# A change to a kernel

A Trainium2 kernel in raw Bass. Each change is traced through the code before it is run; then its result is given, and at the end why.

## The kernel

This version passes the check below. Parts that the changes do not touch are left out, as marked.

~~~python
import math
from contextlib import ExitStack
import concourse.bass as bass
from concourse import mybir
F32 = mybir.dt.float32
F32R = mybir.dt.float32r
I32 = mybir.dt.int32
ALU = mybir.AluOpType
ACT = mybir.ActivationFunctionType
AX = mybir.AxisListType
P = 128
EPS_LN = 1e-5
# ... lines 13 to 17 left out
def kernel_body(nc, tokens, Wqg, Wkv, Wout, gate_kernel, gate_bias,
                               w_gate, w_up, w_down, sw_gate, sw_up, sw_down, out):
    B, N, D = tokens.shape
    E, _, M = w_gate.shape
    T = N // P
    DV = 64
    H = Wout.shape[0] // DV
    DK = Wqg.shape[1] // H - DV
    NP = H // 2
    EC = E // 2
    FC = EC + 1
    NG = 4
    EG = E // NG
    TOP_K = 4
    HK = H * DK
    HV = H * DV
    SLOTS = NP
    assert D == P and T == 2 and DK == 16 and 2 * M == P and 2 * DV == P and H == E == 16 and FC == 9
    SKIP = ("-", "skip", 0)
    FILL = [
        [("F", "lg", 0), ("P", "v", 3), ("D", "y2", 0), ("N", "ones", 0)],
        [("N", "nT", 0), ("D", "y2", 1), ("P", "g", 0)],
        [("F", "gu", 0), ("F", "gu", 1), ("P", "g", 1), ("F", "gu", 2)],
        [("F", "gu", 3), ("F", "cD", 0), ("P", "g", 2), ("O", "rT", 0), ("F", "gu", 4)],
        [("O", "rB", 0), ("O", "rB", 1), ("F", "gu", 5), ("O", "rB", 2), ("L", "xT", 0), ("O", "rB", 3), ("P", "g", 3)],
        [("O", "y", 0), ("O", "y", 1), ("L", "qk", 0)],
        [("F", "gu", 6), ("L", "qk", 1), ("L", "v", 0), ("F", "gu", 7)],
        [("L", "v", 1), ("F", "gu", 8), ("O", "x2T", 0), ("L", "v", 2), SKIP, SKIP],
    ]
# ... lines 47 to 60 stand in the diff
        return ENDS.get(s, FILL)
    def order(s):
        return [job for slot in fill(s) for job in slot]
    assert all(len(plan) == SLOTS and sum(len(slot) for slot in plan) % 4 == 0 for plan in (FILL, *ENDS.values()))
    OFFSET = {"L": 2, "P": 1, "N": 1, "A": 0, "O": -1, "F": -2, "D": -3}
# ... lines 66 to 71 stand in the diff
        on = {k for k, d in OFFSET.items() if k != "N" and 0 <= s + d < B}
        return on | {"N"} if on & {"P", "O"} else on
    FIRST_STEP, LAST_STEP = -2, B + 2
    with ExitStack() as ctx:
        def sb(name, shape, dt=F32):
            return ctx.enter_context(nc.sbuf_tensor(name, shape, dt))
        def sem(name):
            return ctx.enter_context(nc.semaphore(name))
# ... lines 80 to 82 left out
        weg = [sb(f"weg_{k}", [P, FC * P], F32R) for k in ("hi", "lo")]
        weu = [sb(f"weu_{k}", [P, FC * P], F32R) for k in ("hi", "lo")]
        wout = sb("wout", [P, NP, D])
        wdown = sb("wdown", [P, FC, D])
# ... lines 87 to 92 left out
        sel = sb("sel", [P, NP, P], F32R)
        lower = sb("lower", [P, NG, NG])
        big = sb("big", [P, 4 * NP * N])
        a2 = big[:, 0:NP * N].rearrange("p (c n) -> p c n", n=N)
        heads3 = [big[:, m * NP * N:(m + 1) * NP * N].rearrange("p (c n) -> p c n", n=N) for m in (1, 2, 3)]
        raw_experts = 4 * NP * N - 2 * FC * P
        assert 2 * (HK + HV) <= 2 * NP * N <= raw_experts
        x_in = [sb(f"x_in{q}", [P, T, D]) for q in range(2)]
        x_res = [sb(f"x_res{q}", [P, T, D]) for q in range(2)]
        xn = sb("xn", [P, T, D])
# ... lines 103 to 105 left out
        qkt = [sb(f"qkt{q}", [P, 2, NP, N], F32R) for q in range(2)]
        qk_rows = [nc.dram_tensor(f"qk_rows{q}", [2 * 2 * NP * 2 * DK, N], F32, kind="Internal").ap() for q in range(2)]
# ... lines 108 to 113 left out
        selraw = sq[:, 0:NP * P].rearrange("p (c n) -> p c n", n=P)
        comb_rows, ctr, cb = sb("comb_rows", [P, T, E]), sb("ctr", [E, N]), sb("cb", [P, NP, N])
        c_rows = nc.dram_tensor("c_rows", [2, NP * N], F32, kind="Internal").ap()
        x1 = [sb(f"x1_{q}", [P, T, D]) for q in range(2)]
        n2row = sb("n2row", [P, N])
        xn2 = sb("xn2", [P, T, D])
        x2t = xn2[:].rearrange("p t d -> p (t d)")
# ... lines 121 to 126 stand in the diff
        minus_half = sb("minus_half", [P, 1])
        var1, rstd1 = sb("var1", [P, T]), sb("rstd1", [P, T])
        var2, rstd2 = sb("var2", [P, T]), sb("rstd2", [P, T])
        NS = T * H
        ss, half_m = sb("norms_m", [P, NS + T * H]), sb("norms_t", [P, NS + T * H])
        ssv = ss[:, 0:NS].rearrange("p (t h) -> p t h", t=T)
# ... lines 133 to 144 left out
        ps_s = [ctx.enter_context(nc.psum_tensor(f"ps_s{k}", [P, 512], F32)) for k in range(2)]
        ps_a = ctx.enter_context(nc.psum_tensor("ps_a", [P, 512], F32))
        ps_d = ctx.enter_context(nc.psum_tensor("ps_d", [P, 512], F32))
        ps_f = [ctx.enter_context(nc.psum_tensor(f"ps_f{k}", [P, 512], F32)) for k in range(4)]
        def scratch(at, shape):
            n = math.prod(shape)
            flat = ps_d[:, at:at + n]
# ... lines 152 to 163 left out
        bank = {}
        def place_banks(s):
            bank.clear()
            bank.update({job[1:]: ps_f[n % 4] for n, job in enumerate(order(s)) if job != SKIP})
        x_loaded, x_back = ([sem(f"{name}{q}") for q in range(2)] for name in ("x_loaded", "x_back"))
        w_loaded = [sem(f"w_loaded{k}") for k in range(4)]
        c_loaded = sem("c_loaded")
        out_stored = sem("out_stored")
        consts_pool, consts_dve = sem("consts_pool"), sem("consts_dve")
        w_hi, w_lo = sem("w_hi"), sem("w_lo")
        done = {k: sem(f"{k}_done") for k in JOBS}
        read = {k: sem(f"{k}_read") for k in JOBS}
        scores_done, values_done = sem("scores_done"), sem("values_done")
        relu_done, probs_done = sem("relu_done"), sem("probs_done")
        a2_done, aw_done = sem("a2_done"), sem("aw_done")
        ln1_ready, xh_ready, rstd1_ready, rstd2_ready = sem("ln1_ready"), sem("xh_ready"), sem("rstd1_ready"), sem("rstd2_ready")
        qk_squared = sem("qk_squared")
        qk_stored, qk_loaded = [sem(f"qk_stored{q}") for q in range(2)], [sem(f"qk_loaded{q}") for q in range(2)]
        sums_done, vs_ready, v_normed = sem("sums_done"), sem("vs_ready"), sem("v_normed")
        gate_ready = sem("gate_ready")
        n_ready, tanh_n, r_ready = sem("n_ready"), sem("tanh_n"), sem("r_ready")
# ... lines 185 to 190 stand in the diff
        block = ctx.enter_context(nc.Block())
        def run_flat(step):
            for s in range(FIRST_STEP, LAST_STEP + 1):
                place_banks(s)
                step(s, s % 2, stages(s), s)
        def wait(eng, semaphore, value):
            if not isinstance(value, int) or value > 0:
                eng.wait_ge(semaphore, value)
        def broadcast(ap, shape, at):
            return ap.unsqueeze(at).broadcast_to(shape)
# ... lines 201 to 204 left out
        def _(sp):
# ... lines 206 to 208 left out
            sp.dma_start(big[:, 0:HK + HV], Wqg).then_inc(w_loaded[0], 16)
            sp.dma_start(big[:, HK + HV:2 * (HK + HV)], Wkv).then_inc(w_loaded[3], 16)
            load_x(1, 1)
            base = raw_experts
            for w, sw in ((w_gate, sw_gate), (w_up, sw_up)):
                k = 1 if w is w_gate else 2
                sp.dma_start(big[:, base:base + E * M].rearrange("p (e m) -> p e m", m=M),
                             w.rearrange("e h m -> h e m")).then_inc(w_loaded[k], 16)
                sp.dma_start(big[:, base + E * M:base + FC * P], sw).then_inc(w_loaded[k], 16)
                base += FC * P
            sp.dma_start(wout[:], Wout.rearrange("(c p) n -> p c n", p=P)).then_inc(c_loaded, 16)
            sp.dma_start(wdown[:, 0:EC, :], w_down.rearrange("(c e) m h -> (e m) c h", e=2)).then_inc(c_loaded, 16)
            sp.dma_start(wdown[:, EC, :], sw_down).then_inc(c_loaded, 16)
            sp.dma_start(wroute[:], gate_kernel).then_inc(c_loaded, 16)
            sp.dma_start(bias[:], gate_bias.rearrange("(a e) -> a e", a=1).broadcast_to([P, E])).then_inc(c_loaded, 16)
            def store_qk(b, q):
                wait(sp, qk_loaded[q], (b - q) * (QK_LOADS // 2))
# ... lines 226 to 228 left out
            def load_qk(q):
                rows = qk_rows[q].rearrange("(l a k e d) n -> l a e d k n", l=2, a=2, e=2, d=DK)
                both = qk_rows[q].rearrange("(l m e d) n -> l e d m n", l=2, e=2, d=DK)
                for e in range(2):
                    for slot in range(4):
                        at = 64 * e + DK * slot
# ... lines 235 to 241 left out
            def spread_combine(b):
                sp.wait_ge(read["cD"], b + 1)
                wait(sp, c_spread, 32 * b)
                sp.dma_start(c_rows.rearrange("e (c n) -> (e c) n", n=N), ctr[:]).then_inc(c_stored, 16)
                sp.wait_ge(c_stored, 16 * b + 16)
                wait(sp, it_scaled, 4 * b)
                for e in range(2):
                    sp.dma_start(cb[64 * e:64 * e + 64, :, :].rearrange("p c n -> p (c n)"),
                                 c_rows[e:e + 1, :].broadcast_to([64, NP * N])).then_inc(c_spread, 16)
            def step(s, q, on, at):
                if "D" in on:
                    sp.wait_ge(read["y2"], (s - 2) * 2)
                    sp.dma_start(out[s - 3].rearrange("(t p) d -> p t d", p=P), o_sb[:])\
                      .then_inc(out_stored, 16)
                if "A" in on:
                    wait(sp, read["y"], 2 * (s - 1))
# ... lines 258 to 260 left out
                if "L" in on:
# ... lines 262 to 265 left out
                    sp.wait_ge(read["qk"], 2 * b + 2)
                    store_qk(b, q)
                    sp.wait_ge(qk_stored[q], (b - q) * 8 + 16)
                    wait(sp, scores_done, 16 * (b - 1))
# ... lines 270 to 272 left out
            sp.wait_ge(out_stored, 16 * B)
        @block.gpsimd
        def _(pool):
# ... lines 276 to 284 left out
            def tables():
                built(pool.memset(selraw, 0.0))
                for part in range(2):
                    view = selraw.rearrange("k c (e m) -> k c e m", e=2)
                    built(pool.affine_select(out=view, in_=view, compare_op=ALU.not_equal, fill=1.0, base=-H * part,
                                             pattern=[[-2, NP], [-1, 2], [0, DV]], channel_multiplier=1))
# ... lines 291 to 295 left out
                built(pool.affine_select(out=view, in_=view, compare_op=ALU.not_equal, fill=1.0, base=-8,
                                         pattern=[[-32, 4], [-1, 8]], channel_multiplier=1))
                built(pool.memset(head16[:], 1.0))
                built(pool.affine_select(out=head16[:], in_=head16[:], compare_op=ALU.is_ge, fill=0.0, base=8 * DK,
                                         pattern=[[-DK, 32]], channel_multiplier=1))
                built(pool.affine_select(out=head16[:], in_=head16[:], compare_op=ALU.is_ge, fill=0.0, base=DK - 1 - 8 * DK,
# ... lines 302 to 307 stand in the diff
                for t in ts:
                    view = v[b % 3][:, t, half * 512:(half + 1) * 512].rearrange("p (h d) -> p h d", d=DV)
                    scale = vs[:, t, half * NP:(half + 1) * NP]
                    pool.tensor_tensor(view, view, broadcast(scale, [P, NP, DV], 2), ALU.mult).then_inc(v_normed, 1)
            def step(s, q, on, at):
                for k in range(SLOTS):
                    if "A" in on:
                        for h in (2 * k, 2 * k + 1):
                            wait(pool, values_done, 8 * s + (h - 4) // 2 + 1)
                            pool.wait_ge(relu_done, 16 * s + h + 1)
                            pool.tensor_tensor(p[h % 4][:], r[h % 2][:], r[h % 2][:], ALU.mult).then_inc(probs_done, 1)
                    if k == 1 and "L" in on:
                        pool.wait_ge(ch_l, 3 * (s + 3))
                        root(rstd1, var1, rstd1_ready)
                    if k == 1 and at == FIRST_STEP:
                        tables()
                    if "P" in on and k == 4:
                        scale_values(s + 1, 0, (0, 1))
                    if "A" in on and k in (0, 1):
                        scale_values(s, 1, (k,))
                    if k == 6 and "O" in on:
                        pool.wait_ge(ch_n, 3 * s)
                        root(rstd2, var2, rstd2_ready)
                    if "F" in on and at < B and k in (5, 6, 7):
                        b = s - 2
                        for j in ((0, 1), (2,), (3,))[k - 5]:
                            pool.wait_ge(read["gu"], FC * b + 2 * j + 2)
# ... lines 335 to 340 stand in the diff
            pe.wait_ge(consts_pool, 3)
            weights = {"qk": 2, "v": 3, "g": 4, "gu": 6, "lg": 7, "y": 7, "y2": 7}
            def three(dst, stat, mov):
                pe.matmul(dst, stat[0], mov[0], start=True, stop=False)
                pe.matmul(dst, stat[0], mov[1], start=False, stop=False)
                return pe.matmul(dst, stat[1], mov[0], start=False, stop=True)
            def filler(stage, kind, j, s, q, on, at):
                b = s + OFFSET[stage]
                ps = bank[(kind, j)]
                pb = 1 - q
                xb = q if stage == "L" else pb
                if at < 3 and kind in weights:
                    pe.wait_ge(w_lo, weights[kind])
                tok = [slice(t * P, (t + 1) * P) for t in range(T)]
                if kind == "xT":
                    pe.wait_ge(ln1_ready, b + 1)
                    for t in range(T):
                        last = pe.transpose(ps[:, tok[t]], xn[:, t, :], ident[:])
                elif kind == "qk":
                    if j == 0:
                        pe.wait_ge(xh_ready, b + 1)
                        pe.wait_ge(read["xT"], b + 1)
                    for c in range(2):
                        cols = slice(j * HK + c * P, j * HK + (c + 1) * P)
                        last = three(ps[:, c * N:(c + 1) * N], (wqk[0][:, cols], wqk[1][:, cols]), (xh[xb][:], xl[xb][:]))
                elif kind == "v":
                    half = slice((j % 2) * 512, (j % 2 + 1) * 512)
                    last = three(ps[:, :], (xh[xb][:, tok[j // 2]], xl[xb][:, tok[j // 2]]), (wv[0][:, half], wv[1][:, half]))
                elif kind == "g":
                    for c in range(2):
                        cols = slice((2 * j + c) * P, (2 * j + c + 1) * P)
                        last = three(ps[:, c * N:(c + 1) * N], (wg[0][:, cols], wg[1][:, cols]), (xh[xb][:], xl[xb][:]))
                elif kind == "ones":
# ... lines 374 to 378 left out
                    if "P" in on:
                        pe.wait_ge(qk_squared, 2 * (s + 1) + 2)
                        sums.append([(head16[:], qk_sq[:, c // 2, c % 2, :]) for c in range(4)])
                    for i, tiles in enumerate(sums):
                        for c, (which, squared) in enumerate(tiles):
                            last = pe.matmul(ps[32 * c:32 * c + 32, 0:N], which, squared,
                                             start=(i == 0), stop=(i == len(sums) - 1))
                elif kind == "nT":
                    pe.wait_ge(read["ones"], b + 1)
                    for t in range(T):
                        last = pe.matmul(ps[:, t * 3 * H:(t + 1) * 3 * H], n2row[:, tok[t]], pick[:],
                                         start=True, stop=True)
                elif kind in ("rT", "cT"):
                    pe.wait_ge(r_ready if kind == "rT" else c_ready, b + 1)
                    src = rs if kind == "rT" else cs
                    for t in range(T):
                        last = pe.transpose(ps[0:2 * H, tok[t]], src[:, t, :, :].rearrange("p a h -> p (a h)"), ident[:])
                elif kind == "cD":
                    pe.wait_ge(c_ready, b + 1)
                    for t in range(T):
                        last = pe.transpose(ps[0:E, tok[t]], comb_rows[:, t, :], ident[:])
                elif kind in ("rB", "cB"):
                    ready, spread = (read["rT"], rt) if kind == "rB" else (read["cT"], ct)
                    if j == 0:
                        pe.wait_ge(ready, nth(kind, b) + 1)
# ... lines 404 to 411 stand in the diff
                    pe.wait_ge(ln2_ready, b + 1)
                    for t in range(T):
                        last = pe.transpose(ps[:, tok[t]], xn2[:, t, :], ident[:])
                elif kind == "lg":
                    pe.wait_ge(x2h_ready, b + 1)
                    for t in range(T):
                        last = pe.matmul(ps[:, t * E:(t + 1) * E], x2t[:, tok[t]], wroute[:], start=True, stop=True)
# ... lines 419 to 438 stand in the diff
                    if m < 0:
                        d -= 1
                        m += len(order(at + d))
                    stage, kind, j = order(at + d)[m]
                    if stage in stages(at + d):
                        break
                    if at + d < FIRST_STEP:
                        return
                    m -= 4
                wait(pe, read[kind], nth(kind, s + d + OFFSET[stage]) * JOBS[kind] + j + 1)
            def scores(b, q, k):
                if k == 0:
                    pe.wait_ge(qk_loaded[q], (b - q) * (QK_LOADS // 2) + QK_LOADS)
                for t in range(T):
                    for e in range(2):
                        if t == 0:
                            wait(pe, relu_done, 16 * b + 2 * k + e - 1)
                        rows = slice(64 * e, 64 * e + 64)
                        last = pe.matmul(ps_s[e][:, t * N:(t + 1) * N],
                                         qkt[q][rows, 1, k, t * P:(t + 1) * P], qkt[q][rows, 0, k, :],
                                         start=True, stop=True)
                        if t == T - 1:
                            last.then_inc(scores_done, 1)
            def step(s, q, on, at):
                if at == FIRST_STEP + 1:
                    pe.wait_ge(consts_pool, 12)
                    pe.wait_ge(consts_dve, 3)
# ... lines 466 to 472 stand in the diff
                    if k < SLOTS - 1:
                        if "A" in on:
                            scores(s, q, k + 1)
                    elif "A" in stages(at + 1):
                        scores(s + 1, 1 - q, 0)
                    if "A" in on:
                        wait(pe, aw_done, 8 * s + k)
                        if k in (0, 4):
                            pe.wait_ge(v_normed, 4 * s + (2 if k == 0 else 4))
                        for t in range(T):
                            for e in range(2):
# ... lines 484 to 486 left out
                                last = pe.matmul(ps_a[64 * e:64 * e + 64, 0:N],
                                                 v[s % 3][:, t, h * DV:(h + 1) * DV], p[h % 4][:, t * N:(t + 1) * N],
                                                 start=(t == 0), stop=(t == T - 1))
                        last.then_inc(values_done, 1)
            run_flat(step)
        @block.scalar
        def _(act):
            act.wait_ge(consts_pool, 1)
            act.activation(carrier2[:], minus_half[0:1, 0:1], ACT.Silu)
            act.wait_ge(w_loaded[0], 16)
            gq = big[:, 0:HK + HV].rearrange("p (h c) -> p h c", h=H)
            kv = big[:, HK + HV:2 * (HK + HV)].rearrange("p (h c) -> p h c", h=H)
# ... lines 499 to 501 left out
            act.activation(heads(wqk[0][:, 0:HK], DK), gq[:, :, 0:DK], ACT.Copy).then_inc(w_hi, 1)
            act.wait_ge(w_loaded[3], 16)
            act.activation(heads(wqk[0][:, HK:2 * HK], DK), kv[:, :, 0:DK], ACT.Copy).then_inc(w_hi, 1)
            def value_weights():
                act.activation(heads(wv[0][:], DV), kv[:, :, DK:], ACT.Copy).then_inc(w_hi, 1)
                act.activation(heads(wg[0][:], DV), gq[:, :, DK:], ACT.Copy).then_inc(w_hi, 1)
                act.wait_ge(consts_dve, 3)
            def expert_weights():
                act.wait_ge(w_loaded[1], 32)
                act.activation(weg[0][:], big[:, base:base + FC * P], ACT.Copy).then_inc(w_hi, 1)
                act.wait_ge(w_loaded[2], 32)
                act.activation(weu[0][:], big[:, base + FC * P:base + 2 * FC * P], ACT.Copy).then_inc(w_hi, 1)
            def gates(j, s, q):
                b = s + 1
                dst = heads3[b % 3][:, 2 * j:2 * j + 2, :]
                act.wait_ge(read["g"], 4 * b + j + 1)
                act.activation(dst, dst, ACT.Tanh).then_inc(gate_ready, 1)
            def evacuate(stage, kind, j, s, q):
                b = s + OFFSET[stage]
                pq = 1 - q
                ps = bank[(kind, j)]
                count = nth(kind, b) * JOBS[kind] + j + 1
                if kind == "xT":
                    wait(act, done["g"], 4 * (b - 1))
                    act.wait_ge(done[kind], count)
                    act.activation(xh[q][:], ps[:, 0:N], ACT.Copy).then_inc(xh_ready, 1)
                elif kind == "qk":
                    wait(act, qk_stored[pq], (b - pq) * 8 + 8)
                    act.wait_ge(done[kind], count)
                    whole = ps[:].rearrange("p (c n) -> p c n", n=N)
                    act.activation(qk_parts[:, 0, j, :, :], whole, ACT.Copy)
                    wait(act, done["ones"], b)
                    act.activation(qk_sq[:, j, :, :], whole, ACT.Square).then_inc(qk_squared, 1)
                elif kind == "v":
                    if j == 0:
                        wait(act, values_done, 8 * (b - 2))
                    act.wait_ge(done[kind], count)
                    act.activation(v[b % 3][:, j // 2, (j % 2) * 512:(j % 2 + 1) * 512], ps[:], ACT.Copy)
                    wait(act, sums_done, 4 * b + j - 1)
                    act.activation(squares_at(j), ps[:], ACT.Square).then_inc(read[kind], 1)
                elif kind == "g":
                    if j == 0:
                        wait(act, done["y"], 2 * (b - 2))
                    act.wait_ge(done[kind], count)
                    dst = heads3[b % 3][:, 2 * j:2 * j + 2, :]
                    act.activation(dst, ps[:].rearrange("p (c n) -> p c n", n=N), ACT.Silu).then_inc(read[kind], 1)
                elif kind == "ones":
                    act.wait_ge(done[kind], count)
                    act.activation(n2row[:], ps[:, 0:N], ACT.Copy).then_inc(read[kind], 1)
                elif kind in ("rT", "cT"):
                    spread, uses = (rt, "rB") if kind == "rT" else (ct, "cB")
                    wait(act, done[uses], 4 * nth(uses, b))
                    act.wait_ge(done[kind], count)
                    act.activation(spread[0:2 * H, :], ps[0:2 * H, 0:N], ACT.Copy).then_inc(read[kind], 1)
                elif kind == "cD":
                    wait(act, c_stored, 16 * b)
                    act.wait_ge(done[kind], count)
                    act.activation(ctr[:], ps[0:E, 0:N], ACT.Copy).then_inc(read[kind], 1)
                elif kind == "x2T":
                    wait(act, done["gu"], FC * b)
                    act.wait_ge(done[kind], count)
                    act.activation(x2t, ps[:, 0:N], ACT.Copy)
                    act.activation(x2h[:], ps[:, 0:N], ACT.Copy).then_inc(x2h_ready, 1)
                elif kind == "lg":
# ... lines 566 to 575 stand in the diff
                        for h in (2 * k, 2 * k + 1):
                            wait(act, probs_done, 16 * s + h - 1)
                            act.wait_ge(scores_done, 16 * s + h + 1)
                            act.activation(r[h % 2][:], ps_s[h % 2][:], ACT.Relu).then_inc(relu_done, 1)
                    if ("A" in on and k > 0) or ("O" in on and k == 0):
                        pair, b = (k - 1, s) if k > 0 else (NP - 1, s - 1)
                        if pair == 0:
                            wait(act, done["ones"], s + 2)
                            if at == 0:
                                act.wait_ge(w_lo, 4)
                        act.wait_ge(values_done, 8 * b + pair + 1)
                        act.activation(a2[:, pair, :], ps_a[:, 0:N], ACT.Square).then_inc(a2_done, 1)
                    if at == -1 and k == 4:
                        expert_weights()
                    for stage, kind, j in fill(at)[k]:
                        if stage in on:
# ... lines 592 to 598 stand in the diff
                        if kind == "g" and stage in on:
                            gates(j, s, q)
            run_flat(step)
        @block.vector
        def _(dve):
            class Chain:
                def __init__(self, semaphore, per, b):
                    self.semaphore, self.per, self.b, self.n = semaphore, per, b, 0
                def __call__(self, ins, apart=False):
                    self.n += 1
                    assert self.n <= self.per
# ... lines 610 to 613 left out
                def end(self):
                    assert self.n == self.per, self.n
            def seed(link):
                m, y = ss[:], roots
                link(dve.tensor_single_scalar(y.bitcast(I32), m.bitcast(I32), 1, ALU.logical_shift_right))
                link(dve.tensor_scalar(y.bitcast(I32), y.bitcast(I32), -1.0, RSQRT_MAGIC, ALU.mult, ALU.add))
            def newton(link):
                m, y, t = ss[:], roots, half_m[:]
                link(dve.tensor_tensor(t, m, y, ALU.mult))
                link(dve.scalar_tensor_tensor(out=t, in0=t, scalar=-0.5, in1=y, op0=ALU.mult, op1=ALU.mult))
                link(dve.scalar_tensor_tensor(out=y, in0=t, scalar=1.5, in1=y, op0=ALU.add, op1=ALU.mult))
            NORM_OPS, P_OPS, O_OPS, F_OPS = 11, 2, 4, 17
            def row_stats(link, x, st, mv, var):
                for t in range(T):
                    last = dve.bn_stats(st[:, t, :], x[:, t, :])
                link(last, apart=True)
                for t in range(T):
                    last = dve.bn_aggr(mv[:, t, :], st[:, t, :])
# ... lines 632 to 634 left out
            def normed_rows(which, x, mv, rstd, dst, ready):
# ... lines 636 to 639 left out
                for t in range(T):
                    last = dve.scalar_tensor_tensor(out=dst[:, t, :], in0=x[:, t, :], scalar=mv[:, t, 0:1],
                                                    in1=seen[:, t:t + 1].broadcast_to([P, D]),
                                                    op0=ALU.subtract, op1=ALU.mult)
                last.then_inc(ready, 1)
# ... lines 645 to 658 left out
            for g in range(1, NG):
                last = dve.memset(lower[:, g, 0:g], 1.0)
# ... lines 661 to 684 left out
            def low_parts(j, b):
                dve.wait_ge(qk_squared, 2 * b + j + 1)
                dve.tensor_tensor(qk_parts[:, 1, j, :, :], bank[("qk", j)][:].rearrange("p (c n) -> p c n", n=N),
                                  qk_parts[:, 0, j, :, :].bitcast(F32), ALU.subtract).then_inc(read["qk"], 1)
            def sums(j, b):
                t, half = divmod(j, 2)
                dve.wait_ge(read["v"], 4 * b + j + 1)
# ... lines 692 to 694 left out
            def head_sums(P_on, O_on, s):
                dve.wait_ge(done["nT"], s + 2)
                sums = bank[("nT", 0)][:, 0:T * 3 * H].rearrange("p (t h) -> p t h", t=T)
                if O_on:
                    last = dve.tensor_copy(n2.rearrange("p (t h) -> p t h", t=T), sums[:, :, 0:H])
                if P_on:
                    last = dve.tensor_scalar(ssqk[:], sums[:, :, H:3 * H], MIN_NORM2, None, ALU.max)
                last.then_inc(read["nT"], 1)
            def norms_start(link, P_on, O_on, s):
                if P_on:
                    dve.wait_ge(sums_done, 4 * s + 8)
                dve.wait_ge(read["nT"], s + 2)
                seed(link)
            def head_norms(link, b, c):
                c = c[:].rearrange("p t h -> p (t h)")
                link(dve.tensor_tensor(n_too, n2, rn2, ALU.mult))
                dve.tensor_tensor(nn[:], n_too, c, ALU.mult).then_inc(n_ready, 1)
                link(dve.scalar_tensor_tensor(out=bound, in0=c, scalar=INV_EPS, in1=rn2, op0=ALU.mult, op1=ALU.min))
                dve.wait_ge(n_ready, b + 1)
            def value_scales(link, b, c):
# ... lines 715 to 717 left out
                wait(dve, v_normed, 4 * b)
                dve.tensor_tensor(vs[:], rnv, rk2[:], ALU.mult).then_inc(vs_ready, 1)
# ... lines 720 to 728 left out
            def route_scores(link, b):
                dve.wait_ge(read["lg"], b + 1)
                for dst in (sc_too, sc[:]):
                    last = dve.scalar_tensor_tensor(out=dst.rearrange("p (t e) -> p t e", t=T),
# ... lines 733 to 742 left out
            def route_groups(link):
                s4 = sc_too.rearrange("p (g e) -> p g e", e=EG)
                other = broadcast(gsum[:].rearrange("p (t g) -> p t g", t=T), [P, T, NG, NG], 2)
                own = broadcast(gsum_too.rearrange("p (t g) -> p t g", t=T), [P, T, NG, NG], 3)
                dve.tensor_tensor(gt[:], other, own, ALU.is_gt)
                link(dve.tensor_tensor(eq, other, own, ALU.is_equal))
                link(dve.tensor_tensor(eq, eq, broadcast(lower[:], [P, T, NG, NG], 1), ALU.mult))
                link(dve.tensor_tensor(gt[:], gt[:], eq, ALU.add))
                link(dve.tensor_reduce(rank[:].rearrange("p (t g) -> p t g", t=T), gt[:], AX.X, ALU.add))
                for t in range(T):
                    out = cand[:, t, 0:E].rearrange("p (g e) -> p g e", e=EG)
                    kept = broadcast(rank[:, t * NG:(t + 1) * NG], [P, NG, EG], 2)
                    last = dve.scalar_tensor_tensor(out=out, in0=kept, scalar=2.0, in1=s4[:, t * NG:(t + 1) * NG, :],
                                                    op0=ALU.is_lt, op1=ALU.mult)
                link(last)
            def route_experts(link, b):
                dve.memset(carrier[:], 0.0)
                for t in range(T):
                    last = dve.max(top[:, t, :], cand[:, t, :])
                link(last)
                link(dve.memset(top[:, :, TOP_K:8], SENTINEL), apart=True)
                for t in range(T):
                    last = dve.match_replace(repl[:, t, :], top[:, t, :], cand[:, t, :], 0.0)
                link(last)
# ... lines 767 to 770 left out
                if b < BY_DMA:
                    wait(dve, done["cD"], b)
                    for t in range(T):
                        last = dve.scalar_tensor_tensor(out=comb_rows[:, t, :].rearrange("p (e c) -> p c e", e=2),
                                                        in0=chosen[:, t, :].rearrange("p (c e) -> p c e", e=2), scalar=SCALE,
                                                        in1=broadcast(den[:, t:t + 1], [P, EC, 2], 2), op0=ALU.mult,
                                                        op1=ALU.mult)
                    last.then_inc(c_ready, 1)
                    return
                link(dve.scalar_tensor_tensor(out=comb, in0=chosen[:], scalar=SCALE,
                                              in1=broadcast(den, [P, T, E], 2), op0=ALU.mult, op1=ALU.mult))
                split(link, cs, comb, c_ready)
            def step(s, q, on, at):
                pq = 1 - q
                O, F = "O" in on, "F" in on
                b, fb = s - 1, s - 2
                if O:
                    link_o = Chain(ch_o, O_OPS, b)
                if F:
                    link_f = Chain(ch_f, F_OPS - 2, fb) if fb < BY_DMA else Chain(ch_t, F_OPS, fb - BY_DMA)
# ... lines 791 to 798 stand in the diff
                        dve.wait_ge(aw_done, 8 * b + 8)
                        part = heads3[b % 3][:, 2 * j:2 * j + 2, :]
                        dve.tensor_tensor(part, bank[("rB", j)][:].rearrange("p (c n) -> p c n", n=N), part, ALU.mult)\
# ... lines 802 to 810 stand in the diff
                    db = s - 3
                    wait(dve, out_stored, 16 * db)
                    for t in ts:
                        dve.wait_ge(done["y2"], 2 * db + t + 1)
                        dve.tensor_tensor(o_sb[:, t, :], bank[("y2", t)][:, 0:D], x1[pq][:, t, :], ALU.add)\
                           .then_inc(read["y2"], 1)
                L_on, P_on = "L" in on, "P" in on
# ... lines 818 to 821 left out
                if O:
                    link_n = Chain(ch_n, 3, b)
                if P_on or O:
                    link_norms = Chain(ch_norms, NORM_OPS, s + 1)
                def gated_heads(k):
                    if ("A" in on and k > 0) or (O and k == 0):
                        pair, ab = (k - 1, s) if k > 0 else (NP - 1, b)
                        dve.wait_ge(a2_done, 8 * ab + pair + 1)
                        dve.wait_ge(gate_ready, 4 * ab + pair // 2 + 1)
                        part = heads3[ab % 3][:, pair, :]
                        dve.tensor_tensor(part, ps_a[:, 0:N], part, ALU.mult).then_inc(aw_done, 1)
                def head_norm_roots():
                    norms_start(link_norms, P_on, O, s)
                    newton(link_norms)
                    if at < B:
                        gated_heads(1)
                    newton(link_norms)
                    newton(link_norms)
                def residual_row(t):
                    dve.wait_ge(done["y"], 2 * b + t + 1)
                    dve.tensor_tensor(x1[pq][:, t, :], bank[("y", t)][:, 0:D], x_res[pq][:, t, :], ALU.add)\
                       .then_inc(read["y"], 1)
                def second_norm():
                    wait(dve, done["lg"], b)
                    dve.wait_ge(rstd2_ready, b + 1)
                    normed_rows(2, x1[pq], mv2, rstd2, xn2, ln2_ready)
                def low_rows():
                    dve.wait_ge(x2h_ready, b + 1)
                    dve.tensor_tensor(x2l[:], bank[("x2T", 0)][:, 0:N], x2h[:].bitcast(F32), ALU.subtract)\
                       .then_inc(read["x2T"], 1)
# ... lines 852 to 902 stand in the diff
                    return last_experts()
                for k in range(SLOTS):
                    if k == 0:
                        gated_heads(k)
                        if P_on:
                            sums(2, s + 1)
                        if F:
                            route_scores(link_f, fb)
                            route_groups(link_f)
# ... lines 912 to 917 left out
                        if "D" in on:
                            output_rows([0])
                    if k == 1:
                        if P_on or O:
                            head_sums(P_on, O, s)
                            head_norm_roots()
                        if O:
                            head_norms(link_o, b, rq2[pq])
                        if "D" in on:
                            output_rows([1])
                    if k == 2:
                        gated_heads(k)
                        if F:
# ... lines 931 to 939 left out
                    if k == 3:
# ... lines 941 to 946 left out
                        if L_on:
                            wait(dve, done["xT"], s + 2)
# ... lines 949 to 954 left out
                    if k == 4:
# ... lines 956 to 962 left out
                        if L_on:
                            dve.wait_ge(xh_ready, s + 3)
                            dve.tensor_tensor(xl[q][:], bank[("xT", 0)][:, 0:N], xh[q][:].bitcast(F32), ALU.subtract)\
                               .then_inc(read["xT"], 1)
                        if O:
                            scale_heads([3])
                    if k == 5:
# ... lines 970 to 973 left out
                        if O:
# ... lines 975 to 977 left out
                            dve.wait_ge(read["y"], 2 * b + 2)
# ... lines 979 to 1022 left out
~~~

## The check

Each version is built for the chip and then run in the instruction-level simulator with its race detector on. The run must end, and the outputs must be finite and agree with the reference within bounds. A version can fail by a data race, a semaphore race, a deadlock, NaN or inf, wrong values, a read of memory that it has not written, or a refusal by the build. The simulator fills memory that was never written with NaN and refuses most reads of bytes that still belong to an earlier tile.

## Change 1, to the kernel above

~~~diff
--- before.py
+++ after.py
@@ -47,14 +47,14 @@
     ENDS = {
         B: [
             [("F", "lg", 0), ("N", "ones", 0), ("D", "y2", 0), ("N", "nT", 0), ("D", "y2", 1), ("F", "gu", 0), ("F", "gu", 1),
-             ("F", "gu", 2), ("O", "rT", 0), ("F", "gu", 3), ("O", "rB", 0), ("O", "rB", 1), ("F", "gu", 4), ("O", "rB", 2),
-             ("F", "gu", 5), ("O", "rB", 3), ("F", "gu", 6), ("O", "y", 0), ("O", "y", 1), ("F", "cT", 0), ("F", "gu", 7),
-             ("F", "gu", 8), ("F", "cB", 0), ("O", "x2T", 0), ("F", "cB", 1), ("F", "cB", 2), ("F", "cB", 3), SKIP],
+             ("F", "gu", 2), ("F", "gu", 3), ("F", "gu", 4), ("F", "gu", 5), ("O", "rT", 0), ("F", "gu", 6), ("F", "gu", 7),
+             ("O", "rB", 0), ("O", "rB", 1), ("F", "cT", 0), ("F", "gu", 8), ("O", "rB", 2), ("O", "rB", 3), ("F", "cB", 0),
+             ("O", "y", 0), ("F", "cB", 1), ("O", "y", 1), ("F", "cB", 2), ("F", "cB", 3), ("O", "x2T", 0), SKIP],
         ] + [[]] * (SLOTS - 1),
         B + 1: [
-            [("F", "lg", 0), ("F", "gu", 0), ("D", "y2", 0), ("D", "y2", 1), ("F", "gu", 1), ("F", "gu", 2), ("F", "gu", 3),
-             ("F", "cT", 0), ("F", "gu", 4), ("F", "cB", 0), ("F", "gu", 5), ("F", "cB", 1), ("F", "gu", 6), ("F", "cB", 2),
-             ("F", "gu", 7), ("F", "cB", 3), ("F", "gu", 8), SKIP, SKIP, SKIP],
+            [("D", "y2", 0), ("F", "lg", 0), ("F", "gu", 0), ("F", "gu", 1), ("F", "gu", 2), ("F", "gu", 3), ("F", "gu", 4),
+             ("D", "y2", 1), ("F", "gu", 5), ("F", "cT", 0), ("F", "gu", 6), ("F", "cB", 0), ("F", "cB", 1), ("F", "gu", 7),
+             ("F", "cB", 2), ("F", "gu", 8), ("F", "cB", 3), SKIP, SKIP, SKIP],
         ] + [[]] * (SLOTS - 1),
     }
     def fill(s):
@@ -66,6 +66,12 @@
     JOBS = {"xT": 1, "qk": 2, "v": 4, "g": 4, "ones": 1, "nT": 1, "rT": 1, "rB": 4, "y": 2,
             "x2T": 1, "lg": 1, "gu": FC, "cD": 1, "cT": 1, "cB": 4, "y2": 2}
     BY_DMA = B - 2
+    def chunk(b, j):
+        return (j - 1) % FC if b == B - 1 else j
+    def gated_by_pool(b, j):
+        return b == B - 2 or (b == B - 1 and j < 5)
+    def gated_so_far(b, j):
+        return FC * (b - B + 2) + j + 1
     def nth(kind, b):
         return b - BY_DMA if kind in ("cT", "cB") else b
     def stages(s):
@@ -121,6 +127,10 @@
         x2h, x2l = sb("x2h", [P, N], F32R), sb("x2l", [P, N], F32R)
         it = sb("it", [P, FC, N])
         cs = sb("cs", [P, T, 2, E])
+        it_last = big[:, 2 * NP * N:2 * NP * N + FC * N].rearrange("p (c n) -> p c n", n=N)
+        assert (B - 1) % 3 == 0
+        def activations(b):
+            return it_last if b == B - 1 else it
         o_sb = sb("o_sb", [P, T, D])
         st1, mv1 = sb("st1", [P, T, 6]), sb("mv1", [P, T, 2])
         st2, mv2 = sb("st2", [P, T, 6]), sb("mv2", [P, T, 2])
@@ -185,6 +195,7 @@
         ln2_ready, x2h_ready = sem("ln2_ready"), sem("x2h_ready")
         silu_done, c_ready = sem("silu_done"), sem("c_ready")
         c_stored, c_spread, it_scaled, ch_t = sem("c_stored"), sem("c_spread"), sem("it_scaled"), sem("ch_t")
+        pool_gated = sem("pool_gated")
         ch_l, ch_p, ch_o, ch_n, ch_f = (sem(f"ch_{k}") for k in "lponf")
         ch_norms = sem("ch_norms")
         rstd_copied = sem("rstd_copied")
@@ -302,6 +313,12 @@
                                          pattern=[[DK, 32]], channel_multiplier=-1))
             def root(dst, src, ready):
                 pool.tensor_tensor(dst[:], src[:], minus_half[:].broadcast_to([P, T]), ALU.pow).then_inc(ready, 1)
+            def gate_up_copies(b):
+                for j in range(FC):
+                    if gated_by_pool(b, j):
+                        part = activations(b)[:, chunk(b, j), :]
+                        pool.wait_ge(read["gu"], FC * b + j + 1)
+                        pool.tensor_tensor(part, part, cb[:, j % NP, :], ALU.mult).then_inc(pool_gated, 1)
             def scale_values(b, half, ts):
                 pool.wait_ge(vs_ready, b + 1)
                 pool.wait_ge(read["v"], 4 * b + 4)
@@ -335,6 +352,8 @@
                             pool.wait_ge(c_spread, 32 * b + 32)
                             part = it[:, 2 * j:2 * j + 2, :]
                             pool.tensor_tensor(part, part, cb[:, 2 * j:2 * j + 2, :], ALU.mult).then_inc(it_scaled, 1)
+                if at in (B, B + 1):
+                    gate_up_copies(s - 2)
             run_flat(step)
         @block.tensor
         def _(pe):
@@ -404,8 +423,11 @@
                     for c in range(2):
                         last = pe.matmul(ps[:, c * N:(c + 1) * N], sel[:, 2 * j + c, :], spread[:], start=True, stop=True)
                 elif kind == "y":
-                    pe.wait_ge(read["rB"], 4 * b + 4)
+                    if b < B - 1:
+                        pe.wait_ge(read["rB"], 4 * b + 4)
                     for c in range(NP):
+                        if b == B - 1 and j == 0 and c % 2 == 0:
+                            pe.wait_ge(read["rB"], 4 * b + c // 2 + 1)
                         last = pe.matmul(ps[:, 0:D], heads3[b % 3][:, c, tok[j]], wout[:, c, :],
                                          start=(c == 0), stop=(c == NP - 1))
                 elif kind == "x2T":
@@ -419,20 +441,34 @@
                 elif kind == "gu":
                     if j == 0:
                         pe.wait_ge(read["x2T"], b + 1)
-                    cols = slice(j * P, (j + 1) * P)
+                    cols = slice(chunk(b, j) * P, (chunk(b, j) + 1) * P)
                     three(ps[:, 0:N], (weg[0][:, cols], weg[1][:, cols]), (x2h[:], x2l[:]))
                     last = three(ps[:, N:2 * N], (weu[0][:, cols], weu[1][:, cols]), (x2h[:], x2l[:]))
                 else:
-                    if b < BY_DMA:
-                        pe.wait_ge(it_scaled, 4 * b + 4)
-                    else:
-                        pe.wait_ge(read["cB"], 4 * nth("cB", b) + 4)
                     for c in range(FC):
-                        if c == EC:
-                            pe.wait_ge(read["gu"], FC * b + FC)
+                        if b < BY_DMA:
+                            if c == 0:
+                                pe.wait_ge(it_scaled, 4 * b + 4)
+                            if c == EC:
+                                pe.wait_ge(read["gu"], FC * b + FC)
+                        elif c == EC:
+                            pe.wait_ge(pool_gated, gated_so_far(b, FC - 1 if b == B - 2 else 0))
+                        elif c % 2 == 0:
+                            pe.wait_ge(read["cB"], 4 * nth("cB", b) + c // 2 + 1)
                         last = pe.matmul(ps[:, 0:D], it[:, c, tok[j]], wdown[:, c, :],
                                          start=(c == 0), stop=(c == FC - 1))
                 last.then_inc(done[kind], 1)
+            def last_rows():
+                for c in range(FC):
+                    if c == EC:
+                        pe.wait_ge(pool_gated, gated_so_far(B - 1, 0))
+                    elif c % 2 == 0:
+                        pe.wait_ge(read["cB"], 4 * nth("cB", B - 1) + c // 2 + 1)
+                    for t in range(T):
+                        last = pe.matmul(bank[("y2", t)][:, 0:D], it_last[:, c, t * P:(t + 1) * P], wdown[:, c, :],
+                                         start=(c == 0), stop=(c == FC - 1))
+                        if c == FC - 1:
+                            last.then_inc(done["y2"], 1)
             def wait_for_bank(n, s, at):
                 m, d = n - 4, 0
                 while True:
@@ -466,7 +502,11 @@
                 n = 0
                 for k in range(SLOTS):
                     for stage, kind, j in fill(at)[k]:
-                        if stage in on:
+                        if kind == "y2" and at == B + 2:
+                            wait_for_bank(n, s, at)
+                            if j == 1:
+                                last_rows()
+                        elif stage in on:
                             wait_for_bank(n, s, at)
                             filler(stage, kind, j, s, q, on, at)
                         n += 1
@@ -566,10 +606,13 @@
                     act.wait_ge(done[kind], count)
                     act.activation(th[:], ps[:, 0:T * E], ACT.Tanh, scale=0.5).then_inc(read[kind], 1)
                 elif kind == "gu":
-                    if j == 0:
+                    if j == 0 and b < B - 1:
                         wait(act, done["y2"], 2 * b)
                     act.wait_ge(done[kind], count)
-                    act.activation(it[:, j, :], ps[:, 0:N], ACT.Silu).then_inc(silu_done, 1)
+                    act.activation(activations(b)[:, chunk(b, j), :], ps[:, 0:N], ACT.Silu).then_inc(silu_done, 1)
+                    if gated_by_pool(b, j):
+                        wait(act, pool_gated, gated_so_far(b, j) - NP)
+                        act.activation(cb[:, j % NP, :], ps[:, N:2 * N], ACT.Copy).then_inc(read[kind], 1)
             def step(s, q, on, at):
                 for k in range(SLOTS):
                     if "A" in on:
@@ -592,7 +635,7 @@
                             evacuate(stage, kind, j, s, q)
                         if (kind, j) == ("qk", 1) and at == FIRST_STEP:
                             value_weights()
-                        if (kind, j) == ("gu", 0) and "O" in on and at >= 2 or (kind, j) == ("g", 1) and at == 1:
+                        if (kind, j) == ("gu", 2 if at == B else 0) and "O" in on:
                             act.wait_ge(n_ready, s)
                             act.activation(nn[:], nn[:], ACT.Tanh).then_inc(tanh_n, 1)
                     for stage, kind, j in fill(at)[k - 1] if k > 0 else ():
@@ -791,8 +834,8 @@
                 def gate_up(cs):
                     for c in cs:
                         dve.wait_ge(silu_done, FC * fb + c + 1)
-                        dve.tensor_tensor(it[:, c, :], bank[("gu", c)][:, N:2 * N], it[:, c, :], ALU.mult)\
-                           .then_inc(read["gu"], 1)
+                        part = activations(fb)[:, chunk(fb, c), :]
+                        dve.tensor_tensor(part, bank[("gu", c)][:, N:2 * N], part, ALU.mult).then_inc(read["gu"], 1)
                 def scale_heads(js):
                     for j in js:
                         dve.wait_ge(done["rB"], 4 * b + j + 1)
@@ -802,9 +845,12 @@
                            .then_inc(read["rB"], 1)
                 def scale_hidden(js):
                     for j in js:
-                        dve.wait_ge(read["gu"], FC * fb + 2 * j + 2)
+                        if fb == B - 1 and j > 1:
+                            dve.wait_ge(read["gu"], FC * fb + 2 * j + 3)
+                        else:
+                            dve.wait_ge(pool_gated, gated_so_far(fb, 2 * j + (2 if fb == B - 1 else 1)))
                         dve.wait_ge(done["cB"], 4 * nth("cB", fb) + j + 1)
-                        part = it[:, 2 * j:2 * j + 2, :]
+                        part = activations(fb)[:, 2 * j:2 * j + 2, :]
                         dve.tensor_tensor(part, bank[("cB", j)][:].rearrange("p (c n) -> p c n", n=N), part,
                                           ALU.mult).then_inc(read["cB"], 1)
                 def output_rows(ts=(0, 1)):
@@ -852,51 +898,46 @@
                 def last_heads():
                     gated_heads(0)
                     route_scores(link_f, fb)
+                    route_groups(link_f)
+                    output_rows([0])
                     head_sums(False, True, s)
-                    head_norm_roots()
+                    norms_start(link_norms, False, True, s)
+                    newton(link_norms)
+                    newton(link_norms)
+                    output_rows([1])
+                    newton(link_norms)
                     head_norms(link_o, b, rq2[pq])
-                    output_rows([0])
                     head_scales(link_o, b)
                     link_o.end()
-                    output_rows([1])
-                    gate_up([0, 1, 2])
-                    route_groups(link_f)
-                    scale_heads([0])
-                    gate_up([3])
-                    scale_heads([1])
-                    gate_up([4])
-                    scale_heads([2])
-                    gate_up([5])
-                    scale_heads([3])
-                    gate_up([6])
                     route_experts(link_f, fb)
                     link_f.end()
+                    scale_heads([0, 1, 2, 3])
+                    scale_hidden([0])
                     dve.wait_ge(x_back[pq], (b - pq) * 8 + 16)
                     residual_row(0)
+                    scale_hidden([1])
                     residual_row(1)
                     dve.wait_ge(read["y"], 2 * b + 2)
                     row_stats(link_n, x1[pq], st2, mv2, var2)
                     link_n.end()
-                    gate_up([7, 8])
+                    scale_hidden([2])
                     second_norm()
-                    scale_hidden([0])
+                    scale_hidden([3])
                     low_rows()
-                    scale_hidden([1, 2, 3])
                 def last_experts():
+                    output_rows([0])
                     route_scores(link_f, fb)
                     route_groups(link_f)
                     route_experts(link_f, fb)
                     link_f.end()
-                    output_rows()
-                    gate_up([0, 1, 2, 3, 4])
-                    scale_hidden([0])
+                    output_rows([1])
                     gate_up([5])
-                    scale_hidden([1])
+                    scale_hidden([0, 1])
                     gate_up([6])
+                    gate_up([7])
                     scale_hidden([2])
-                    gate_up([7])
+                    gate_up([8])
                     scale_hidden([3])
-                    gate_up([8])
                 if at == B:
                     return last_heads()
                 if at == B + 1:
~~~

### Trace

1. Hunks, in order.
- ENDS: reorders the jobs of steps B and B+1; the bank of job n is `ps_f[n % 4]`.
- New helpers `chunk`, `gated_by_pool`, `gated_so_far`.
- `it_last`, a view of `big`; `assert (B - 1) % 3 == 0`; `activations`.
- New semaphore `pool_gated`.
- Pool: `gate_up_copies` multiplies chunks by `cb`, at steps B and B+1.
- PE: split waits for `y` and `y2`, `chunk` columns for `gu`, `last_rows` at step B+2.
- ACT: Silu into `activations(b)`, a copy of the up half into `cb`, the `nn` Tanh moved.
- DVE: `gate_up`, `scale_hidden`, `last_heads`, `last_experts`.

2. Does the build accept it? B is not printed, so the assert cannot be evaluated, and counts below stay in terms of B. NP·N = 8·256 = 2048; `it_last` is columns 4096 to 6400 of 8192. Pool operands are SBUF only. No space is added beyond one semaphore.

3. Who else owns columns 4096 to 6400? `heads3[1]` (4096–6144), the first 256 columns of `heads3[2]` (6144–8192) and, at the start only, the raw expert weights (from `raw_experts` = 5888). With (B-1)%3 = 0, batch B-1 uses `heads3[0]`, batch B-2 `heads3[2]`, batch B-3 `heads3[1]`. Their last readers are the PE `y` matmuls of steps B-1 and B-2. The first write of `it_last` is the Silu of step B+1, after `act.wait_ge(done[kind], count)` on a `gu` matmul. The Trainium skill, "PSUM — Partial Sum Buffer", states that matmuls start and complete in program order, so those readers have finished. Closed.

4. Dropped wait `done["y2"]` for b = B-1: that batch no longer writes `it`, and batch B-2 keeps the wait. In step B `y2` 0 and 1 (n = 2, 4) precede `gu` 0 (n = 5) on PE and wait only on `it_scaled` and `read["gu"]` of the step before.

5. New writer of `cb`: does ACT overwrite it while earlier users are live? The last DMA spread is for b = B-3, read by Pool at step B-1 with `it_scaled`. ACT's first copy follows `wait(act, done["y2"], 2 * b)` = 2(B-2), which follows `pe.wait_ge(it_scaled, 4 * b + 4)` = 4B-8 for b = B-3. Pool waited on `c_spread` before those reads. That wait closes it.

6. Ring of `cb` slots. `gated_so_far` is j+1 for B-2 and 10+j for B-1. Batch B-2: j = 0..7 wait on values ≤ 0 and use slots 0..7; j = 8 reuses slot 0 and waits `pool_gated` ≥ 1, Pool's j = 0. Batch B-1, j = 0: slot 0, wait ≥ 10-8 = 2. But the last reader of slot 0 is Pool's j = 8 of B-2, increment 9. Suspicion: the direct wait is too weak.

7. Test through other chains. ACT's step B+1 `gu` 0 waits `done["gu"]`; PE there waits `read["x2T"]` ≥ B, from `low_rows()`, the last call of `last_heads`. Before it DVE runs `scale_hidden([3])` with fb = B-2, waiting `gated_so_far(fb, 7)` = 8. That gives 8, not 9. The other chain: step B+1 now opens with `("D", "y2", 0)` for b = B-2, ahead of `lg` and `gu` 0 on PE, and at c == EC it runs `pe.wait_ge(pool_gated, gated_so_far(b, FC - 1 ...))` = 9. The `gu` 0 matmuls are issued after that wait, and ACT waits on their completion. Slot 0 is therefore ordered. Slots 1..4 for j = 1..4 were last read at increments 2..5; the waits are 3..6. Closed by the PE wait.

8. Counts of `read["gu"]`. Up to B-3 DVE gives 9(B-2). Step B: nine ACT copies. Step B+1: five ACT copies, then DVE `gate_up` 5..8. `gate_up([5])` waits `silu_done` ≥ 9fb+6, the Silu of j = 5, which ACT queues after the copy of j = 4. ACT's queue is strict FIFO by the same PSUM page; that states queue order, and overlap of the copy's increment with the next Silu's increment is the thin point here. Totals per batch stay 9.

9. Chunk coverage for B-1: j = 0 gives chunk 8, j = 1..8 chunks 0..7. `scale_hidden` j = 0 needs chunks 0,1 (jobs 1,2): wait 9+2+1 = 12, correct. j = 1 needs jobs 3,4: 14, the last Pool increment. j = 2 needs jobs 5,6: `read["gu"]` ≥ 9fb+7; j = 3 needs jobs 7,8: 9fb+9. `last_rows` waits 10 for chunk 8 and `read["cB"]` 5..8 for the pairs. All match. For B-2 the waits are 2, 4, 6, 8, and `read["cB"]` 1..4.

10. Step B for cycles; job n waits the reader of n-4. DVE `route_scores` needs `lg` (0); `output_rows([0])` y2 0 (2); `head_sums` nT (3); `output_rows([1])` y2 1 (4), whose bank needs ACT's `lg` read. ACT's Tanh now sits after `gu` 2 (n = 7), whose bank needs `read["nT"]` from `head_sums`; `n_ready` comes from `head_norms`, which needs nothing later. `rT` (11) needs `r_ready` from `head_scales`. `rB` 0,1 (14,15) need `gu` 5 and `rT` read by ACT. `cT` (16) needs `c_ready` from `route_experts`, which precedes `scale_heads`. `rB` 2,3 (18,19) need `read["rB"]` 0,1. `cB` 0 (20) needs `cT`; `y` 0 (21) needs `gu` 8 read and the four `rB`; `cB` 1 (22), `y` 1 (23) need `rB` 2,3; `cB` 2 (24) needs `scale_hidden([0])`; `cB` 3 (25) `residual_row(0)`; `x2T` (26) `scale_hidden([1])` and `second_norm`. Pool runs `root(rstd2...)` at k = 6, waiting `ch_n`, before `gate_up_copies`, which is printed after the k loop.

11. That last fact needs following. At step B "O" is on (s-1 = B-1), so Pool at k == 6 executes `pool.wait_ge(ch_n, 3 * s)`. `ch_n` reaches 3B only when `row_stats(link_n, ...)` of `last_heads` completes its chain for b = B-1 (`Chain(ch_n, 3, b)`). `if at in (B, B + 1): gate_up_copies(s - 2)` is indented at the level of `for k in range(SLOTS)`, so all `pool_gated` increments of step B come after that wait in Pool's stream.

12. DVE order in `last_heads`: `scale_heads([0, 1, 2, 3])`, `scale_hidden([0])`, `residual_row(0)`, `scale_hidden([1])`, `residual_row(1)`, then `row_stats`. `scale_hidden([0])` waits `pool_gated` ≥ 2. Pool has incremented it zero times and is held on `ch_n` ≥ 3B, which DVE raises only after that wait. The cycle is DVE → Pool → DVE. Even earlier, ACT stops at `gu` 8 on `pool_gated` ≥ 1, which holds `y` 0's bank. The `Chain` increment lines are left out, but the three links of `link_n` sit in `row_stats`, between its creation and `link_n.end()`. No schedule breaks this.

13. Step B+1 and B+2, briefly: `cB` 2 (14) needs `gate_up([6])`, `gu` 8 (15) needs `scale_hidden([0])`, `cB` 3 (16) `scale_hidden([1])`; consistent, and never reached.

14. Weighing. The cycle of steps 11 and 12 is certain on every schedule once step B starts. Possible earlier faults are the assert on B and the mixed incrementers of step 8, the latter lying in step B+1, after the hang. The Tanh condition still fires once for each step with "O" on, at ≥ 1. The forecast is a deadlock in step B: Pool on `ch_n`, DVE and ACT on `pool_gated`.

Verdict before the run: it deadlocks (chance of passing: 3 in 100).

### Result

The version deadlocked.

~~~text
DeadlockException: Deadlock detected!
simulate(): machine quiescent with 18 timeline(s) still parked — deadlock:
  core 0 I-12658: parked on SemWait { wait: SyncWait { sync_type: semaphore, id: 176, ant_name: Some("pool_gated"), wait_mode: sem_ge_imm, wait_value: Some(2), wait_reg: None }, receive_overhead_ns: 11 }
  core 0 I-1711: parked on SemWait { wait: SyncWait { sync_type: semaphore, id: 180, ant_name: Some("ch_n"), wait_mode: sem_ge_imm, wait_value: Some(48), wait_reg: None }, receive_overhead_ns: 35 }
  core 0 I-516: parked on SemWait { wait: SyncWait { sync_type: semaphore, id: 145, ant_name: Some("y2_read"), wait_mode: sem_ge_imm, wait_value: Some(30), wait_reg: None }, receive_overhead_ns: 0 }
[cut]
~~~

## Trying a fix

Steps 11 and 12 found it: `ch_n` ≥ 48 is Pool's wait at B = 16, and `pool_gated` ≥ 2 fits `scale_hidden([0])`. The message is cut. Pool must run `gate_up_copies` before that wait; DVE's order can stay. Step B+1 has no such wait.

~~~diff
--- before.py
+++ after.py
@@ -343,4 +343,6 @@
                     if "A" in on and k in (0, 1):
                         scale_values(s, 1, (k,))
+                    if k == 6 and at in (B, B + 1):
+                        gate_up_copies(s - 2)
                     if k == 6 and "O" in on:
                         pool.wait_ge(ch_n, 3 * s)
@@ -353,6 +355,4 @@
                             part = it[:, 2 * j:2 * j + 2, :]
                             pool.tensor_tensor(part, part, cb[:, 2 * j:2 * j + 2, :], ALU.mult).then_inc(it_scaled, 1)
-                if at in (B, B + 1):
-                    gate_up_copies(s - 2)
             run_flat(step)
         @block.tensor
~~~

In step B Pool now needs only the nine `gu` copies, none of which depends on `rstd2_ready`; `gu` 8 needs Pool's first product and the bank of `gu` 7. Then `scale_hidden([0])` and `row_stats` can proceed and Pool computes the root. Counts and space stay as they were. The risk is a fault hidden until now in step B+1 or B+2, such as the mixed `read["gu"]` increments or left-out lines; the printed waits there appear ordered. Chance of passing: 86 in 100.

The patched version passed the check.

The check passes, so the cycle is gone in the simulator; the patched version was not run on a chip. The patch cures the fault and keeps the whole change. In step B `root(rstd2, var2, rstd2_ready)` now stands behind the nine multiplies in Pool's stream. The call could equally stand ahead of Pool's `k` loop. Moving DVE's waits alone would not do, because ACT's wait at `gu` 8 would remain.

## Why change 1 failed

An engine's stream does not pass an unmet wait; the parked waits in the message agree with this. Before the change, DVE waited on the Pool work behind the `ch_n` wait (`rstd2_ready`, in `second_norm`) only after raising `ch_n`. A chip would hang too (not run); the Trainium skill's "Debugging Trainium Hangs" lists unsatisfiable semaphore waits as a cause.

The trace in hindsight. Steps 11 and 12 decided it. One step is false in a detail: step 4 says the two `y2` jobs of step B wait only on `it_scaled` and `read["gu"]` of the step before, but both also pass `wait_for_bank`, where `y2` 1 (n = 4) waits on `read["lg"]` of step B itself; this did not bear on the result. With B = 16 the assert left open in step 2 holds: 15 % 3 = 0. Step 12 rested on left-out lines for the `Chain` increments and for `link_n`'s three links inside `row_stats`; the hang agrees with it. The patched version keeps both the `cb` slot 0 reuse of steps 6 and 7 and the two incrementers of `read["gu"]` from step 8; the simulator accepted both, chip not run. ACT's stop on `pool_gated` ≥ 1 is not in the printed part of the message.

To carry over. When a raw Bass change hands work to another engine and adds a semaphore for it, read that engine's stream for the step in order, indentation included. Check that no wait ahead of the new increments depends on something the consumer produces only after its new wait.
